# A change to a kernel

A Trainium2 kernel in Tile for eight cores. Each change is traced through the code before it is run; then its result is given, and at the end why.

## The reference

~~~python
import numpy as np
import jax
import jax.numpy as jnp
def _softmax(x, axis=-1):
    return jax.nn.softmax(x, axis=axis)
def _gelu(x):
    return jax.nn.gelu(x, approximate=True)
def _silu(x):
    return jax.nn.silu(x)
def _sigmoid(x):
    return jax.nn.sigmoid(x)
def _layernorm(x, axis=-1, eps=1e-05):
    m = jnp.mean(x, axis=axis, keepdims=True)
    v = jnp.var(x, axis=axis, keepdims=True)
    return (x - m) / jnp.sqrt(v + eps)
def _scatter_add(tgt, idx, src, axis=0):
    return tgt.at[idx].add(src)
def _segment_sum(src, seg, n):
    return jax.ops.segment_sum(src, seg, n)
kernel_name = 'mk_seq_preln_d1_jaxref_r8_290538'
def setup_float32(seed: int=0):
    np.random.seed(seed)
    _w = jnp.asarray
    def _L0_attn_setup():
        import jax, jax.numpy as jnp
        import numpy as np
        NUM_HEADS = 16
        EPS = 1e-06
        def _split_heads(t, h):
            b, s, d = t.shape
            return t.reshape(b, s, h, d // h).transpose(0, 2, 1, 3)
        key = jax.random.key(0)
        ks = jax.random.split(key, 6)
        b, s, d = (4, 512, 128)
        scale = 1.0 / np.sqrt(d)
        return {'x': jax.random.normal(ks[0], (b, s, d), dtype=jnp.float32), 'wq': jax.random.normal(ks[1], (d, d), dtype=jnp.float32) * scale, 'wk': jax.random.normal(ks[2], (d, d), dtype=jnp.float32) * scale, 'wv': jax.random.normal(ks[3], (d, d), dtype=jnp.float32) * scale, 'wo': jax.random.normal(ks[4], (d, d), dtype=jnp.float32) * scale, 'bo': jnp.zeros((d,), dtype=jnp.float32)}
    _L0_attn_in = _L0_attn_setup()
    def _L0_ffn_setup():
        import jax, jax.numpy as jnp
        import numpy as np
        S, B, H, F, E, K = (256, 2, 128, 256, 8, 2)
        def _moe_forward(hidden_states, router_w, w1, b1, w2, b2):
            s, b, h = hidden_states.shape
            T = s * b
            x = hidden_states.reshape(T, h)
            logits = jnp.einsum('th,eh->te', x, router_w)
            topk_logits, topk_idx = jax.lax.top_k(logits, K)
            probs = jax.nn.softmax(topk_logits, axis=-1)
            combine = jnp.zeros((T, E), dtype=x.dtype)
            combine = combine.at[jnp.arange(T)[:, None], topk_idx].add(probs.astype(x.dtype))
            hmid = jnp.einsum('th,efh->etf', x, w1) + b1[:, None, :]
            hmid = jax.nn.gelu(hmid, approximate=False)
            y = jnp.einsum('etf,ehf->eth', hmid, w2) + b2[:, None, :]
            out = jnp.einsum('eth,te->th', y, combine)
            return out.reshape(s, b, h)
        key = jax.random.key(0)
        ks = jax.random.split(key, 6)
        std = 0.02
        return {'hidden_states': jax.random.normal(ks[0], (S, B, H), dtype=jnp.float32), 'router_w': jax.random.normal(ks[1], (E, H), dtype=jnp.float32) * std, 'w1': jax.random.normal(ks[2], (E, F, H), dtype=jnp.float32) * (1.0 / np.sqrt(H)), 'b1': jnp.zeros((E, F), dtype=jnp.float32), 'w2': jax.random.normal(ks[3], (E, H, F), dtype=jnp.float32) * (1.0 / np.sqrt(F)), 'b2': jnp.zeros((E, H), dtype=jnp.float32)}
    _L0_ffn_in = _L0_ffn_setup()
    _d = {'L0_attn_x': _L0_attn_in['x'], 'L0_attn_wq': _L0_attn_in['wq'], 'L0_attn_wk': _L0_attn_in['wk'], 'L0_attn_wv': _L0_attn_in['wv'], 'L0_attn_wo': _L0_attn_in['wo'], 'L0_attn_bo': _L0_attn_in['bo'], 'L0_ffn_router_w': _L0_ffn_in['router_w'], 'L0_ffn_w1': _L0_ffn_in['w1'], 'L0_ffn_b1': _L0_ffn_in['b1'], 'L0_ffn_w2': _L0_ffn_in['w2'], 'L0_ffn_b2': _L0_ffn_in['b2']}
    _x0 = _d['L0_attn_x']
    _d['L0_attn_x'] = jax.random.normal(jax.random.fold_in(jax.random.key(0), 1), (4, 1024, 128), dtype=_x0.dtype)
    del _x0
    return _d
def reference_float32(L0_attn_x, L0_attn_wq, L0_attn_wk, L0_attn_wv, L0_attn_wo, L0_attn_bo, L0_ffn_router_w, L0_ffn_w1, L0_ffn_b1, L0_ffn_w2, L0_ffn_b2):
    def _L0_attn_ref(x, wq, wk, wv, wo, bo):
        import jax, jax.numpy as jnp
        import numpy as np
        NUM_HEADS = 16
        EPS = 1e-06
        def _split_heads(t, h):
            b, s, d = t.shape
            return t.reshape(b, s, h, d // h).transpose(0, 2, 1, 3)
        h = NUM_HEADS
        q = _split_heads(x @ wq.T, h)
        k = _split_heads(x @ wk.T, h)
        v = _split_heads(x @ wv.T, h)
        qf = jax.nn.elu(q) + 1.0
        kf = jax.nn.elu(k) + 1.0
        k_sum = jnp.sum(kf, axis=-2)
        denom = jnp.sum(qf * k_sum[:, :, None, :], axis=-1, keepdims=True) + EPS
        kv = jnp.einsum('bhsd,bhse->bhde', kf, v)
        q_kv = jnp.einsum('bhsd,bhde->bhse', qf, kv)
        out = q_kv / denom
        b, _, s, dh = out.shape
        out = out.transpose(0, 2, 1, 3).reshape(b, s, h * dh)
        return out @ wo.T + bo
    def _L0_ffn_ref(hidden_states, router_w, w1, b1, w2, b2):
        import jax, jax.numpy as jnp
        import numpy as np
        S, B, H, F, E, K = (256, 2, 128, 256, 8, 2)
        def _moe_forward(hidden_states, router_w, w1, b1, w2, b2):
            s, b, h = hidden_states.shape
            T = s * b
            x = hidden_states.reshape(T, h)
            logits = jnp.einsum('th,eh->te', x, router_w)
            topk_logits, topk_idx = jax.lax.top_k(logits, K)
            probs = jax.nn.softmax(topk_logits, axis=-1)
            combine = jnp.zeros((T, E), dtype=x.dtype)
            combine = combine.at[jnp.arange(T)[:, None], topk_idx].add(probs.astype(x.dtype))
            hmid = jnp.einsum('th,efh->etf', x, w1) + b1[:, None, :]
            hmid = jax.nn.gelu(hmid, approximate=False)
            y = jnp.einsum('etf,ehf->eth', hmid, w2) + b2[:, None, :]
            out = jnp.einsum('eth,te->th', y, combine)
            return out.reshape(s, b, h)
        return _moe_forward(hidden_states, router_w, w1, b1, w2, b2)
    x = L0_attn_x
    x = x + _L0_attn_ref(_layernorm(x, axis=-1), L0_attn_wq, L0_attn_wk, L0_attn_wv, L0_attn_wo, L0_attn_bo)
    x = x + _L0_ffn_ref(_layernorm(x, axis=-1), L0_ffn_router_w, L0_ffn_w1, L0_ffn_b1, L0_ffn_w2, L0_ffn_b2)
    return x
_drawn_inputs = setup_float32
def setup_float32(seed=0):
    import zlib
    import numpy as np
    out = dict(_drawn_inputs(seed))
    spreads = {'L0_attn_bo': (0.0, 0.1), 'L0_ffn_b1': (0.0, 0.1), 'L0_ffn_b2': (0.0, 0.1)}
    factors = {}
    for name, (base, spread) in spreads.items():
        noise = np.random.default_rng([zlib.crc32(name.encode()), seed]).standard_normal(out[name].shape)
        drawn = base * np.exp(spread * noise) if base else spread * noise
        out[name] = jnp.asarray(drawn.astype(out[name].dtype))
    for name, factor in factors.items():
        out[name] = (out[name] * factor).astype(out[name].dtype)
    return out
def setup_inputs():
    return {k: jnp.asarray(v).astype(jnp.bfloat16) for k, v in setup_float32(0).items()}
def reference(**inputs):
    out = reference_float32(**{k: v.astype(jnp.float32) for k, v in inputs.items()})
    return jax.tree.map(lambda v: v.astype(jnp.bfloat16), out)
~~~

## The kernel

This version passes the check below. Lines that stand in the diff are not repeated here, as marked.

~~~python
from concourse import mybir, bass
from concourse.replica_groups import get_cc_xor_peer_info
BF = mybir.dt.bfloat16
F32 = mybir.dt.float32
ACT = mybir.ActivationFunctionType
ALU = mybir.AluOpType
ENG = mybir.EngineType
def input_shard_spec():
    return {"L0_attn_x": (("core_a", "core_b"), None, None)}
def kernel(tc, ins, outs):
    nc = tc.nc
    out = outs[0]
    x = ins["L0_attn_x"]
    mult, add, sub, vmax, vmin = ALU.mult, ALU.add, ALU.subtract, ALU.max, ALU.min
    peh = nc.tensor.partition_id() % 2
    dvh = nc.vector.partition_id() % 2
    poh = nc.gpsimd.partition_id() % 2
    with (
        tc.sbuf_pool(name="const", bufs=1) as cp,
        tc.sbuf_pool(name="work", bufs=1) as wp,
        tc.sbuf_pool(name="gel", bufs=5) as gp,
        tc.psum_pool(name="psm", bufs=1) as pm,
    ):
        ov = out.rearrange("b s h -> (b s) h").rearrange("(r p j) h -> p r (j h)", r=8, p=128)
        every = wp.tile([128, 2, 8, 256], BF, name="every")
        ob = wp.tile([128, 2, 256], BF, name="ob")
        w1T = wp.tile([128, 16, 128], BF, name="w1T")
        w2T = wp.tile([128, 16, 128], BF, name="w2T")
        xm = wp.tile([128, 512], BF, name="xm")
        cB = wp.tile([128, 512], BF, name="cB")
        at = wp.tile([128, 512], BF, name="at")
        wT = wp.tile([128, 3, 128], BF, name="wT")
        cx = wp.tile([128, 32, 16], BF, name="cx")
        rdyn = wp.tile([128, 2], BF, name="rdyn")
        rdyn2 = wp.tile([128, 2], BF, name="rdyn2")
        order_region = tc.manual_schedule(engines={ENG.PE, ENG.DVE, ENG.Activation, ENG.Pool})
        order_region.__enter__()
        with tc.psum_pool(name="psa", bufs=1) as pa:
            xq = [wp.tile([128, 4, 128], BF, name=f"xq{k}") for k in (0, 1)]
            xv = x[0, :, :].rearrange("(g p j) h -> p g j h", g=2, j=4)
            wn = wp.tile([128, 4, 128], BF, name="wn")
            for k in (0, 1):
                nc.sync.dma_start(out=xq[k][:].rearrange("p (g j) h -> p g j h", g=2), in_=xv[:, :, 2 * k:2 * k + 2, :])
            nc.sync.dma_start(out=wn[:, 0, :], in_=ins["L0_attn_wk"][:, :])
            nc.scalar.add_instruction(mybir.InstLoadActFuncSet(
                name=nc.get_next_instruction_name(), act_func_set_id=6,
                engine=ENG.Activation, ins=[], outs=[]))
            for i, n in ((1, "wq"), (2, "wv"), (3, "wo")):
                nc.sync.dma_start(out=wn[:, i, :], in_=ins["L0_attn_" + n][:, :])
            w1n = wp.tile([128, 16, 128], BF, name="w1n")
            nc.sync.dma_start(out=w1n[:], in_=ins["L0_ffn_w1"][:, :, :].rearrange("e (q c) h -> (e q) c h", c=16))
            b1 = wp.tile([128, 16], BF, name="b1")
            nc.sync.dma_start(out=b1[:], in_=ins["L0_ffn_b1"][:, :].rearrange("e (q c) -> (e q) c", c=16))
            bo_col = wp.tile([128, 1], BF, name="bo_col")
            nc.sync.dma_start(out=bo_col[:], in_=ins["L0_attn_bo"][:].rearrange("(p o) -> p o", o=1))
            w2n = wp.tile([128, 8, 256], BF, name="w2n")
            rwn = wp.tile([128, 128], BF, name="rwn")
            nc.vector.memset(rwn[:], 0.0)
            nc.sync.dma_start(out=rwn[0:8, :], in_=ins["L0_ffn_router_w"][:, :])
            b2n = wp.tile([128, 128], BF, name="b2n")
            nc.vector.memset(b2n[:], 0.0)
            nc.sync.dma_start(out=b2n[0:8, :], in_=ins["L0_ffn_b2"][:, :])
            nc.sync.dma_start(out=w2n[:], in_=ins["L0_ffn_w2"][:, :, :].rearrange("e h f -> h e f"))
            bo_z = wp.tile([128, 128], BF, name="bo_z")
            nc.vector.memset(bo_z[:], 0.0)
            nc.sync.dma_start(out=bo_z[0:1, :], in_=ins["L0_attn_bo"][:].rearrange("(o p) -> o p", o=1))
            ones = cp.tile([128, 256], BF, name="ones")
            nc.vector.memset(ones[:], 1.0)
            mean = cp.tile([128, 1], BF, name="mean")
            nc.vector.memset(mean[:], 1.0 / 128)
            eps5 = cp.tile([128, 1], F32, name="eps5")
            nc.vector.memset(eps5[:], 1e-5)
            eps6 = cp.tile([128, 1], F32, name="eps6")
            nc.vector.memset(eps6[:], 1e-6)
# ... lines 75 to 82 stand in the diff
                (eng or nc.gpsimd).memset(t[:], off)
                def fin():
                    nc.gpsimd.affine_select(out=t[:], in_=t[:], compare_op=ALU.not_equal, fill=dia,
                                            base=0, pattern=[[-1, n]], channel_multiplier=1)
                return t, fin
            def band(t, n, width, chan):
                nc.gpsimd.affine_select(out=t[:], in_=t[:], compare_op=ALU.is_ge, fill=0.0,
                                        base=0, pattern=[[1, n]], channel_multiplier=-chan)
                nc.gpsimd.affine_select(out=t[:], in_=t[:], compare_op=ALU.is_ge, fill=0.0,
                                        base=width - 1, pattern=[[-1, n]], channel_multiplier=chan)
            ident, f_ident = diagm("ident", 0.0, 1.0)
            f_ident()
            cen, f_cen = diagm("cen", -1.0 / 128, 127.0 / 128, eng=nc.vector)
            nident, f_nident = diagm("nident", 0.0, -1.0, eng=nc.vector)
# ... lines 97 to 103 stand in the diff
            nc.gpsimd.memset(rdyn2[:, bass.ds(poh, 1)], 0.0)
            nc.gpsimd.affine_select(out=m16[:], in_=m16[:], compare_op=ALU.is_ge, fill=0.0,
                                    base=0, pattern=[[-8, 16]], channel_multiplier=1)
            nc.gpsimd.affine_select(out=m16[:], in_=m16[:], compare_op=ALU.is_ge, fill=0.0,
                                    base=7, pattern=[[8, 16]], channel_multiplier=-1)
            mask = cp.tile([128, 16, 8], BF, name="mask")
            nc.gpsimd.tensor_copy(out=mask[:], in_=m16[:].unsqueeze(2).to_broadcast([128, 16, 8]))
# ... lines 111 to 117 stand in the diff
                    nc.tensor.matmul(wu[:], ones[:, 0:128], ones[:], start=True, stop=True)
            nc.tensor.matmul(wu[:, 0:128], ones[:, 0:128], ones[:, bass.ds(peh * 128, 128)], start=True, stop=True)
            warm(2)
            def nudge():
                nc.tensor.matmul(wu[:, 0:64], ones[:, 0:128], ones[:, 0:64], start=True, stop=True)
            st = wp.tile([128, 8, 6], F32, name="st")
            mv = wp.tile([128, 8, 2], F32, name="mv")
            lv = wp.tile([128, 8], F32, name="lv")
            rs = wp.tile([128, 8], F32, name="rs")
            def loc(h, t):
                g = h if t < 4 else 1 - h
                return xq[(t % 4) // 2][:, bass.ds(g * 2 + t % 2, 1), :].rearrange("p a b -> p (a b)")
            def stats(g):
                def ag(j):
                    nc.vector.bn_aggr(out=mv[:, j, :], in_=st[:, j, :])
                for i in range(4):
                    j = 4 * g + i
                    nc.vector.bn_stats(out=st[:, j, :], in_=loc(dvh, j))
                    if i:
                        ag(j - 1)
                ag(4 * g + 3)
            def rstd(g):
                s = slice(4 * g, 4 * g + 4)
                nc.scalar.activation(out=lv[:, s], in_=mv[:, s, 1], func=ACT.Ln, bias=eps5[:], scale=1.0)
                nc.scalar.activation(out=rs[:, s], in_=lv[:, s], func=ACT.Exp, scale=-0.5)
            xT = wp.tile([128, 2, 512], BF, name="xT")
            xTps = []
            def xtrans(g, tiles):
                if len(xTps) == g:
                    xTps.append(pa.tile([128, 512], BF, name="xTp", tag=f"c{g}"))
                for i in tiles:
                    nc.tensor.transpose(xTps[g][:, i * 128:(i + 1) * 128], loc(peh, 4 * g + i), ident[:])
            krs = []
            def kraw(g):
                kp = pa.tile([128, 4, 128], F32, name="kp", tag=f"c{2 + g}")
                for i in range(4):
                    nc.tensor.matmul(kp[:, i, :], xT[:, g, i * 128:(i + 1) * 128], wT[:, 0, :], start=True, stop=True)
                krs.append(kp)
            xs = wp.tile([128, 8, 128], BF, name="xs")
            w10 = wp.tile([128, 16], BF, name="w10")
            def xscale(g):
                h2 = poh * 2 if g == 0 else (1 - poh) * 2
                for k in (0, 1):
                    s2 = slice(4 * g + 2 * k, 4 * g + 2 * k + 2)
                    nc.gpsimd.tensor_tensor(out=xs[:, s2, :], in0=xq[k][:, bass.ds(h2, 2), :],
                                            in1=rs[:, s2].unsqueeze(2).to_broadcast([128, 2, 128]), op=mult)
            ks = wp.tile([128, 2, 512], BF, name="ks")
            ke = wp.tile([128, 2, 512], BF, name="ke")
            kA = wp.tile([128, 8, 128], BF, name="kA")
            kB = wp.tile([128, 8, 128], BF, name="kB")
            def kscale(g):
                nc.vector.tensor_tensor(out=ks[:, g, :].rearrange("p (a b) -> p a b", a=4), in0=krs[g][:],
                                        in1=rs[:, 4 * g:4 * g + 4].unsqueeze(2).to_broadcast([128, 4, 128]), op=mult)
            def kexp(g):
                nc.scalar.activation(out=ke[:, g, :], in_=ks[:, g, :], func=ACT.Exp)
            def flat(t, g):
                return t[:, 4 * g:4 * g + 4, :].rearrange("p a b -> p (a b)")
            def krelu(g):
                nc.vector.tensor_scalar(out=flat(kB, g), in0=ks[:, g, :], scalar1=0.0, scalar2=None, op0=vmax)
            def kmin(g):
                nc.vector.tensor_scalar(out=flat(kA, g), in0=ke[:, g, :], scalar1=1.0, scalar2=None, op0=vmin)
            def gmm(g, src, first=False, last=False):
# ... lines 180 to 186 stand in the diff
                    w1p[g] = pm.tile([128, 4, 128], F32, name="w1p", tag=tag)
                t = w1p[g]
                for i in tiles:
                    c = 4 * g + i
                    nc.tensor.matmul(t[:, i, :], w1n[:, c, :], ident[:], start=True, stop=False)
                    nc.tensor.matmul(t[:, i, :], w10[:, c:c + 1].to_broadcast([128, 128]), nident[:], start=False, stop=True)
            def w1evac(g):
                nc.scalar.copy(out=w1T[:, 4 * g:4 * g + 4, :], in_=w1p[g][:])
            def w2trans(g, pool, tag, tiles=range(8), t=None):
                if t is None:
                    t = pool.tile([128, 8, 128], BF, name="w2p", tag=tag)
                for i in tiles:
                    nc.tensor.transpose(t[:, i, :], w2n[:, :, 8 * g + i::16], ident[:])
                return t
            def w2evac(g, t, lo_=0, hi_=8):
                nc.vector.tensor_copy(out=w2T[:, 8 * g + lo_:8 * g + hi_, :], in_=t[:, lo_:hi_, :])
            wTp = pm.tile([128, 4, 128], BF, name="wTp", tag="o0")
            wTr = wp.tile([128, 4, 128], BF, name="wTr")
            stats(0)
            stats(1)
            xtrans(0, (0, 1))
            warm(1)
            nc.tensor.transpose(wTp[:, 0, :], wn[:, 0, :], ident[:])
            nc.scalar.copy(out=wTr[:, 0, :], in_=wTp[:, 0, :])
            xtrans(0, (2, 3))
            warm(1)
            nc.scalar.copy(out=xT[:, 0, :], in_=xTps[0][:])
            wkc = pm.tile([128, 128], F32, name="wkc", tag="m0")
            nc.tensor.matmul(wkc[:], cen[:], wTr[:, 0, :], start=True, stop=True)
            nc.scalar.copy(out=wT[:, 0, :], in_=wkc[:])
            rstd(0)
            xscale(0)
            xtrans(1, range(4))
            nc.scalar.copy(out=xT[:, 1, :], in_=xTps[1][:])
            nudge()
            kraw(0)
            for i in (1, 2, 3):
                nc.tensor.transpose(wTp[:, i, :], wn[:, i, :], ident[:])
            rstd(1)
            nc.scalar.copy(out=wTr[:, 1:4, :], in_=wTp[:, 1:4, :])
            nc.gpsimd.tensor_copy(out=w10[:], in_=w1n[:, :, 0])
            nc.gpsimd.tensor_tensor(out=w1n[:, :, 0], in0=b1[:], in1=w10[:], op=add)
# ... lines 229 to 235 stand in the diff
            warm(1)
            kraw(1)
            kexp(0)
            krelu(0)
            x2s = []
            def x2pre(a):
                s = slice(a * 256, (a + 1) * 256)
                x2 = pa.tile([128, 256], F32, name="x2", tag=f"c{a}")
                nc.tensor.matmul(x2[:], cen[:], bo_col[:].to_broadcast([128, 256]), start=True, stop=False)
                nc.tensor.matmul(x2[:], cen[:], xT[:, 0, s], start=False, stop=False)
                x2s.append(x2)
            xsTp = pa.tile([128, 512], BF, name="xsTp", tag="c2")
            for j in range(4):
                nc.tensor.transpose(xsTp[:, j * 128:(j + 1) * 128], xs[:, j, :], ident[:])
            rwT = wp.tile([128, 8], BF, name="rwT")
            rwc = wp.tile([128, 2, 8], BF, name="rwc")
# ... lines 252 to 258 stand in the diff
                             wTr[:, 1:3, :].rearrange("p a b -> p (a b)"), start=True, stop=True)
            nc.scalar.copy(out=rwT[:], in_=misc[:, 256:264])
            nc.scalar.copy(out=wT[:, 1:3, :], in_=wqc[:])
            gtk = pm.tile([128, 129], F32, name="gT", tag="m0")
            gT, ksm = gtk[:, 0:128], gtk[:, 128:129]
            kscale(1)
            gmm(0, kB, first=True)
            kexp(1)
            xsT = wp.tile([128, 512], BF, name="xsT")
            nc.vector.tensor_copy(out=xsT[:], in_=xsTp[:])
            nc.tensor.matmul(misc[:, 264:272], cen[:], rwT[:], start=True, stop=True)
            w1trans(0, "o1")
            nc.scalar.copy(out=rwc[:, 0, :], in_=misc[:, 264:272])
            krelu(1)
            kmin(0)
            qps = []
            for a in (0, 1):
                qp = pa.tile([128, 256], F32, name="qp", tag=f"c{3 - a}")
                nc.tensor.matmul(qp[:], wT[:, 1, :], xsT[:, a * 256:(a + 1) * 256], start=True, stop=True)
                qps.append(qp)
            qe = wp.tile([128, 512], BF, name="qe")
            qm = wp.tile([128, 512], BF, name="qm")
            qf = wp.tile([128, 512], BF, name="qf")
            for a in (0, 1):
                s = slice(a * 256, (a + 1) * 256)
                nc.scalar.activation(out=qe[:, s], in_=qps[a][:], func=ACT.Exp)
            def qmin(a):
                s = slice(a * 256, (a + 1) * 256)
                nc.vector.tensor_scalar(out=qm[:, s], in0=qe[:, s], scalar1=1.0, scalar2=None, op0=vmin)
            def qsum(a):
                s = slice(a * 256, (a + 1) * 256)
                nc.vector.scalar_tensor_tensor(out=qf[:, s], in0=qps[a][:], scalar=0.0, in1=qm[:, s], op0=vmax, op1=add)
            gmm(1, kB)
            gmm(0, kA)
            w1evac(0)
            kmin(1)
            nc.vector.tensor_tensor(out=rwc[:, 1, :], in0=misc[:, 264:272], in1=rwc[:, 0, :], op=sub)
            gmm(1, kA, last=True)
            for i in (0, 1):
# ... lines 298 to 362 stand in the diff
                op = pm.tile([128, n], F32, name="op", tag=tag)
                nc.tensor.matmul(op[:], ident[:], xq[qs[0] // 2][:, bass.ds(peh * 2 + qs[0] % 2, len(qs)), :].rearrange("p a b -> p (a b)"),
                                 start=True, stop=False, skip_group_check=True)
                nc.tensor.matmul(op[:], ones[:, 0:128], bo_z[:].unsqueeze(1).to_broadcast([128, len(qs), 128]),
                                 start=False, stop=False, skip_group_check=True)
                for i, q in enumerate(qs):
                    ops[q] = op[:, i * 128:(i + 1) * 128]
                    nc.tensor.matmul(ops[q], at[:, q * 128:(q + 1) * 128], wTr[:, 3, :], start=False, stop=False, skip_group_check=True)
                return op
            w1evac(2)
            lv2 = wp.tile([128, 4], F32, name="lv2")
            r2 = wp.tile([128, 4], F32, name="r2")
            vr = pa.tile([128, 4], F32, name="vr", tag="c2")
            for j in range(4):
                nc.tensor.matmul(vr[:, j:j + 1], sq[:, j * 128:(j + 1) * 128], mean[:], start=True, stop=True)
            nc.scalar.activation(out=lv2[:], in_=vr[:], func=ACT.Ln, bias=eps5[:], scale=1.0)
            nc.scalar.activation(out=r2[:], in_=lv2[:], func=ACT.Exp, scale=-0.5)
            nc.scalar.add_instruction(mybir.InstLoadActFuncSet(
                name=nc.get_next_instruction_name(), act_func_set_id=10,
                engine=ENG.Activation, ins=[], outs=[]))
# ... lines 383 to 395 stand in the diff
            def router_tail(a):
                s2 = slice(2 * a, 2 * a + 2)
                nc.vector.scalar_tensor_tensor(
                    out=cx[:, 16 * a:16 * a + 16, :],
                    in0=th[:, s2, :].rearrange("p a b -> p (a b)").unsqueeze(2).to_broadcast([128, 16, 16]),
                    scalar=1.0,
                    in1=gsel[:, s2, :].rearrange("p a b -> p (a b)").unsqueeze(2).to_broadcast([128, 16, 16]),
                    op0=add, op1=mult)
            def router_cb(a):
                cBp = pm.tile([128, 256], F32, name="cBp", tag="m1")
                for i in (0, 1):
                    j = 2 * a + i
                    nc.tensor.matmul(cBp[:, i * 128:(i + 1) * 128],
                                     cx[:, 8 * j:8 * j + 8, :].rearrange("p a b -> p (a b)"), hident[:],
                                     start=True, stop=True)
                return cBp
            def router_ev(a, cBp):
                nc.vector.tensor_copy(out=cB[:, a * 256:(a + 1) * 256], in_=cBp[:])
            def dgm(j):
                nc.vector.tensor_scalar(out=dg[:, j, :], in0=ident[:], scalar1=r2[:, j:j + 1], scalar2=None, op0=mult)
            def rbe(rb, n):
                nc.tensor.matmul(rb[:, 0:n], e0[:], ones[:, 0:n], start=True, stop=False, skip_group_check=True)
            def rbm(rb, js):
                for i, j in enumerate(js):
                    nc.tensor.matmul(rb[:, i * 128:(i + 1) * 128], onesz[:], dg[:, j, :], start=False,
                                     stop=(i == len(js) - 1), skip_group_check=True)
            def xmm(rb, js):
# ... lines 423 to 428 stand in the diff
            rbe(rb1, 128)
            w2b = w2trans(1, pm, "o0", range(4))
            dgm(0)
# ... lines 432 to 493 stand in the diff
            rbm(rb2, (2, 3))
            xmm(rb2, (2, 3))
            down(0)
# ... lines 497 to 530 stand in the diff
            scale(7, (0, 4), nc.vector)
            nc.scalar.copy(out=ob[:, 1, 0:128], in_=ops[2])
            down(6)
            scale(7, (4, 6), nc.vector)
            scale(7, (6, 8), nc.vector)
            down(7)
            nc.scalar.copy(out=ob[:, 1, 128:256], in_=ops[3])
        order_region.__exit__(None, None, None)
        with tc.collective(replica_groups=[list(range(8))], shared_outs=[every[:]], sems=5) as cc:
            for arm in tc.SwitchCoreId([ENG.Pool, ENG.SP], n=128):
                r = arm.logical % 8
                base = arm.logical - r
                def nsem(ranks):
                    return sum(bin(get_cc_xor_peer_info(base + k, k).peer_dma_mask).count("1") for k in ranks)
                if r == 0:
                    cc.wait_entry_barrier(synchronizes=[every[:]])
                    nc.sync.dma_start(out=ov[:, 0, 0:256], in_=ob[:, 0, :])
                    cc.wait_inc(cc.sems[0], nsem(range(1, 8)), acquire=[every[:, 0]])
                    nc.sync.dma_start(out=ov[:, 1:8, 0:256], in_=every[:, 0, 1:8, :])
                    nc.sync.dma_start(out=ov[:, 0, 256:512], in_=ob[:, 1, :])
                    cc.wait_inc(cc.sems[1], nsem(range(1, 8)), acquire=[every[:, 1, :, 0:128]])
                    for k, (r0, r1) in enumerate(((1, 3), (3, 6), (6, 8))):
                        cc.wait_inc(cc.sems[2 + k], nsem(range(r0, r1)), acquire=[every[:, 1, r0:r1, 128:256]])
                        nc.sync.dma_start(out=ov[:, r0:r1, 256:512], in_=every[:, 1, r0:r1, :])
                else:
                    info = get_cc_xor_peer_info(arm.logical, r)
                    for sem, a, lo_, hi_ in ((0, 0, 0, 256), (1, 1, 0, 128), (2 + r // 3, 1, 128, 256)):
                        cc.remote_dma(every[:, a, r, lo_:hi_], ob[:, a, lo_:hi_], remote_sem=cc.sems[sem], pid=info.peer_pid,
                                      routing_id=info.peer_routing_id, dma_engine_mask=info.peer_dma_mask)
~~~

## The check

Each version is built for the chip and then run in the instruction-level simulator with its race detector on. The run must end, and the outputs must be finite and agree with the reference within bounds. A version can fail by a data race, a semaphore race, a deadlock, NaN or inf, wrong values, a read of memory that it has not written, or a refusal by the build. The simulator fills memory that was never written with NaN and refuses most reads of bytes that still belong to an earlier tile. Tile gives a tile its slot at its first write; tiles of one tag take their slots in the order in which the code first writes them, while other ready work may be reordered; a deadlock over slots is found when the kernel is built.

## Change 1, to the kernel above

~~~diff
--- before.py
+++ after.py
@@ -75,8 +75,7 @@
             onesz = cp.tile([128, 128], BF, name="onesz")
             nc.vector.memset(onesz[:], 1.0)
             nc.vector.memset(onesz[:, 0:1], 0.0)
-            ksb = wp.tile([128, 176], BF, name="ksb")
-            nc.vector.memset(ksb[:], 0.0)
+            ksb = wp.tile([128, 128], BF, name="ksb")
             e0 = cp.tile([128, 128], BF, name="e0")
             def diagm(name, off, dia, n=128, eng=None):
                 t = cp.tile([n, n], BF, name=name)
@@ -97,7 +96,6 @@
             m16 = cp.tile([128, 16], BF, name="m16")
             nc.vector.memset(m16[:], 1.0)
             nc.vector.memset(rdyn[:, bass.ds(dvh, 1)], 0.0)
-            selD = cp.tile([128, 512], BF, name="selD")
             selE = cp.tile([128, 128], BF, name="selE")
             f_cen()
             f_nident()
@@ -111,7 +109,6 @@
             maskf = mask[:].rearrange("p a b -> p (a b)")
             nc.gpsimd.memset(selE[:], 1.0 / 16)
             band(selE, 128, 16, 16)
-            nc.gpsimd.memset(selD[:], 1.0)
             wu = pm.tile([128, 256], F32, name="wu", tag="o1")
             def warm(n):
                 for _ in range(n):
@@ -180,7 +177,7 @@
                 for j in range(4 * g, 4 * g + 4):
                     f, l = first and j % 4 == 0, last and j % 4 == 3
                     nc.tensor.matmul(ksm, src[:, j, :], ones[:, 0:1], start=f, stop=l, skip_group_check=True)
-                    nc.tensor.matmul(gT, xs[:, j, :], src[:, j, :], start=f, stop=l, skip_group_check=True)
+                    nc.tensor.matmul(gT, xs[:, j, :], src[:, j, :], start=False, stop=l, skip_group_check=True)
             w1p = {}
             def w1trans(g, tag, tiles=range(4)):
                 if g not in w1p:
@@ -229,7 +226,6 @@
             xscale(1)
             nc.gpsimd.memset(e0[:], 0.0)
             nc.gpsimd.memset(e0[:, 0:1], 1.0 / 128)
-            band(selD, 512, 8, 8)
             hident, f_hident = diagm("hident", 0.0, 0.5)
             f_hident()
             kscale(0)
@@ -252,7 +248,8 @@
             rwm = wp.tile([128, 2, 8], BF, name="rwm")
             wocT = wp.tile([128, 128], BF, name="wocT")
             b2e = wp.tile([128, 128], BF, name="b2e")
-            misc = pm.tile([128, 280], F32, name="misc", tag="o0")
+            misc = pm.tile([128, 312], F32, name="misc", tag="o0")
+            lg = misc[:, 280:312].rearrange("p (a b) -> p a b", a=4)
             wqc = pm.tile([128, 2, 128], F32, name="wqc", tag="m1")
             nc.tensor.matmul(misc[:, 256:264], rwn[:], ident[:, 0:8], start=True, stop=True)
             nc.tensor.matmul(wqc[:].rearrange("p a b -> p (a b)"), cen[:],
@@ -298,65 +295,72 @@
                 nc.tensor.matmul(misc[:, 272:280], wn[:, 3, :], rwc[:, i, :], start=(i == 0), stop=(i == 1))
             nc.tensor.matmul(misc[:, 0:128], wn[:, 3, :], cen[:], start=True, stop=True)
             nc.tensor.matmul(misc[:, 128:256], selE[:], b2n[:], start=True, stop=True)
+            gTs = wp.tile([128, 128], BF, name="gTs")
+            nc.scalar.copy(out=gTs[:], in_=gT)
             nc.scalar.copy(out=wocT[:], in_=misc[:, 0:128])
             nc.scalar.copy(out=rwm[:, 0, :], in_=misc[:, 272:280])
-            nc.scalar.copy(out=b2e[:], in_=misc[:, 128:256])
             x2pre(0)
-            w1trans(1, "o1")
-            gTs = wp.tile([128, 128], BF, name="gTs")
             qmin(0)
             qsum(0)
             qmin(1)
-            nc.vector.tensor_tensor(out=ksb[:, 48:64], in0=m16[:], in1=ksm.to_broadcast([128, 16]), op=mult)
-            nc.vector.tensor_copy(out=gTs[:], in_=gT)
+            nc.vector.tensor_tensor(out=ksb[:], in0=maskf, in1=ksm.to_broadcast([128, 128]), op=mult)
             qsum(1)
+            dens = []
+            def denom(a):
+                den = pa.tile([128, 256], F32, name="den", tag=f"c{3 - a}")
+                nc.tensor.matmul(den[:], ksb[:], qf[:, a * 256:(a + 1) * 256], start=True, stop=True)
+                dens.append(den)
+            denom(0)
             kvp = pm.tile([128, 128], F32, name="kvp", tag="m1")
             nc.tensor.matmul(kvp[:], gTs[:], wT[:, 2, :], start=True, stop=True)
-            den = pm.tile([128, 128], F32, name="den", tag="m0")
-            for j in range(4):
-                nc.tensor.matmul(den[:], ksb[:, 48 - 16 * j:176 - 16 * j], qf[:, j * 128:(j + 1) * 128],
-                                 start=(j == 0), stop=(j == 3))
             x2pre(1)
+            denom(1)
+            w1trans(1, "o1")
             kvb = wp.tile([128, 128], BF, name="kvb")
             nc.vector.tensor_tensor(out=kvb[:], in0=kvp[:], in1=maskf, op=mult)
+            nc.vector.tensor_copy(out=b2e[:], in_=misc[:, 128:256])
             nc.vector.tensor_tensor(out=rwm[:, 1, :], in0=misc[:, 272:280], in1=rwm[:, 0, :], op=sub)
-            lnd = wp.tile([128, 128], F32, name="lnd")
-            rden = wp.tile([128, 128], BF, name="rden")
-            nc.scalar.activation(out=lnd[:], in_=den[:], func=ACT.Ln, bias=eps6[:], scale=1.0)
-            nc.scalar.activation(out=rden[:], in_=lnd[:], func=ACT.Exp, scale=-1.0)
-            nums = wp.tile([128, 512], F32, name="nums")
-            nps = []
-            for a in (0, 1):
-                num = pa.tile([128, 256], F32, name="num", tag="c2") if a == 0 else pm.tile([128, 256], F32, name="num", tag="m1")
-                nc.tensor.matmul(num[:], kvb[:], qf[:, a * 256:(a + 1) * 256], start=True, stop=True)
-                nps.append(num)
-            w2a = w2trans(0, pm, "o0")
-            nc.vector.tensor_copy(out=nums[:, 0:256], in_=nps[0][:])
-            nc.scalar.copy(out=nums[:, 256:512], in_=nps[1][:])
-            rdb = pa.tile([128, 512], F32, name="rdb", tag="c3")
-            for j in range(4):
-                nc.tensor.matmul(rdb[:, j * 128:(j + 1) * 128], selD[:, j * 128:(j + 1) * 128], rden[:], start=True, stop=True)
+            lnd = wp.tile([128, 512], F32, name="lnd")
+            rden = wp.tile([128, 512], F32, name="rden")
+            for a in (0, 1):
+                nc.scalar.activation(out=lnd[:, a * 256:(a + 1) * 256], in_=dens[a][:], func=ACT.Ln, bias=eps6[:], scale=1.0)
+            for a in (0, 1):
+                s = slice(a * 256, (a + 1) * 256)
+                nc.scalar.activation(out=rden[:, s], in_=lnd[:, s], func=ACT.Exp, scale=-1.0)
+            num = pm.tile([128, 512], F32, name="num", tag="m0")
+            for a in (0, 1):
+                s = slice(a * 256, (a + 1) * 256)
+                nc.tensor.matmul(num[:, s], kvb[:], qf[:, s], start=True, stop=True)
             w1evac(1)
+            w2a = w2trans(0, pa, "c3")
             w1trans(2, "m1")
             for a in (0, 1):
                 s = slice(a * 256, (a + 1) * 256)
-                nc.vector.tensor_tensor(out=at[:, s], in0=rdb[:, s], in1=nums[:, s], op=mult)
+                nc.vector.tensor_tensor(out=at[:, s], in0=num[:, s], in1=rden[:, s], op=mult)
             w2evac(0, w2a)
             sq = wp.tile([128, 512], BF, name="sq")
             hi = wp.tile([128, 512], BF, name="hi")
-            lg = pm.tile([128, 4, 8], F32, name="lg", tag="m0")
-            for a in (0, 1):
-                s = slice(a * 256, (a + 1) * 256)
-                nc.tensor.matmul(x2s[a][:], wocT[:], at[:, s], start=False, stop=True)
-                nc.scalar.activation(out=sq[:, s], in_=x2s[a][:], func=ACT.Square)
-                nc.vector.tensor_copy(out=hi[:, s], in_=x2s[a][:])
-                nc.gpsimd.memset(hi[0:1, s], 1.0)
             for j in range(4):
                 sj = slice(j * 128, (j + 1) * 128)
                 for i in (0, 1):
-                    nc.tensor.matmul(lg[:, j, 0:8], bo_col[:].to_broadcast([128, 128]), rwc[:, i, :], start=(i == 0), stop=False)
-                    nc.tensor.matmul(lg[:, j, 0:8], xT[:, 0, sj], rwc[:, i, :], start=False, stop=False)
-                    nc.tensor.matmul(lg[:, j, 0:8], at[:, sj], rwm[:, i, :], start=False, stop=(i == 1))
+                    nc.tensor.matmul(lg[:, j, :], bo_col[:].to_broadcast([128, 128]), rwc[:, i, :],
+                                     start=(i == 0 and j == 0), stop=False, skip_group_check=True)
+                    nc.tensor.matmul(lg[:, j, :], xT[:, 0, sj], rwc[:, i, :], start=False, stop=False, skip_group_check=True)
+            for a in (0, 1):
+                s = slice(a * 256, (a + 1) * 256)
+                nc.tensor.matmul(x2s[a][:], wocT[:], at[:, s], start=False, stop=True)
+                nc.scalar.activation(out=sq[:, s], in_=x2s[a][:], func=ACT.Square)
+                for j in (2 * a, 2 * a + 1):
+                    for i in (0, 1):
+                        nc.tensor.matmul(lg[:, j, :], at[:, j * 128:(j + 1) * 128], rwm[:, i, :], start=False,
+                                         stop=(i == 1), skip_group_check=True)
+            mx = wp.tile([128, 4, 8], F32, name="mx")
+            for j in range(4):
+                nc.vector.max(out=mx[:, j, :], in_=lg[:, j, :])
+            for a in (0, 1):
+                s = slice(a * 256, (a + 1) * 256)
+                nc.vector.tensor_copy(out=hi[:, s], in_=x2s[a][:])
+                nc.gpsimd.memset(hi[0:1, s], 1.0)
             ops = {}
             def opinit(qs, tag):
                 n = 128 * len(qs)
@@ -383,13 +387,10 @@
             w1trans(3, "o1")
             dg = wp.tile([128, 4, 128], BF, name="dg")
             ls = wp.tile([128, 4, 8], F32, name="ls")
-            mx = wp.tile([128, 4, 8], F32, name="mx")
             ms = wp.tile([128, 4], F32, name="ms")
             gsel = wp.tile([128, 4, 8], F32, name="gsel")
             lz = wp.tile([128, 4, 8], F32, name="lz")
             th = wp.tile([128, 4, 8], F32, name="th")
-            for j in range(4):
-                nc.vector.max(out=mx[:, j, :], in_=lg[:, j, :])
             def router_th():
                 nc.vector.tensor_tensor(out=lz[:], in0=ls[:], in1=r2[:].unsqueeze(2).to_broadcast([128, 4, 8]), op=mult)
                 nc.scalar.activation(out=th[:], in_=lz[:], func=ACT.Tanh, scale=0.5)
@@ -423,6 +424,10 @@
                 n = 128 * len(js)
                 s = slice(128 * js[0], 128 * js[0] + n)
                 nc.vector.tensor_tensor(out=xm[:, s], in0=rb[:, 0:n], in1=hi[:, s], op=mult)
+            nc.vector.tensor_tensor(out=ms[:], in0=mx[:, :, 0], in1=mx[:, :, 1], op=add)
+            nc.vector.tensor_tensor(out=gsel[:], in0=lg, in1=mx[:, :, 1:2].to_broadcast([128, 4, 8]), op=ALU.is_ge)
+            nc.vector.scalar_tensor_tensor(out=ls[:], in0=lg, scalar=2.0,
+                                           in1=ms[:].unsqueeze(2).to_broadcast([128, 4, 8]), op0=mult, op1=sub)
             rb0 = pa.tile([128, 256], F32, name="rb0", tag="c3")
             rb1 = pm.tile([128, 128], F32, name="rb1", tag="m1")
             rbe(rb0, 128)
@@ -432,62 +437,60 @@
             rbm(rb0, (0,))
             dgm(1)
             rbm(rb1, (1,))
+            router_th()
             w2trans(1, pm, "o0", range(4, 8), w2b)
-            nc.vector.tensor_tensor(out=gsel[:], in0=lg[:], in1=mx[:, :, 1:2].to_broadcast([128, 4, 8]), op=ALU.is_ge)
             xmm(rb0, (0,))
             xmm(rb1, (1,))
-            nc.vector.tensor_tensor(out=ms[:], in0=mx[:, :, 0], in1=mx[:, :, 1], op=add)
-            nc.vector.scalar_tensor_tensor(out=ls[:], in0=lg[:], scalar=2.0,
-                                           in1=ms[:].unsqueeze(2).to_broadcast([128, 4, 8]), op0=mult, op1=sub)
-            router_th()
-        with tc.psum_pool(name="psh", bufs=2, reuse_waits="tile") as ph:
-            hps = {}
-            def fill(i, p=(0, 8)):
-                qd, hh = order[i]
-                if p[0] == 0:
-                    hps[i] = ph.tile([128, 8, 128], F32, name="hp", tag="hp")
-                for c in range(*p):
-                    nc.tensor.matmul(hps[i][:, c, :], w1T[:, 8 * hh + c, :], xm[:, qd * 128:(qd + 1) * 128], start=True, stop=True)
-            def opb2(qs):
-                for q in qs:
-                    nc.tensor.matmul(ops[q], cB[:, q * 128:(q + 1) * 128], b2e[:], start=False, stop=False, skip_group_check=True)
-            ges, gss = {}, {}
-            def gelu(i, p=(0, 8)):
-                if p[0] == 0:
-                    ges[i] = gp.tile([128, 8, 128], BF, name="ge_")
-                nc.scalar.activation(out=ges[i][:, p[0]:p[1], :], in_=hps[i][:, p[0]:p[1], :], func=ACT.Gelu)
-            def scale(i, p, eng):
-                qd = order[i][0]
-                if p[0] == 0:
-                    gss[i] = gp.tile([128, 8, 128], BF, name="gs")
-                n = p[1] - p[0]
-                eng.tensor_tensor(out=gss[i][:, p[0]:p[1], :], in0=ges[i][:, p[0]:p[1], :],
-                                  in1=cB[:, qd * 128:(qd + 1) * 128].unsqueeze(1).to_broadcast([128, n, 128]), op=mult)
-            def scales(i):
-                scale(i, (0, 6), nc.vector)
-                scale(i, (6, 8), nc.gpsimd)
-            def down(i, p=(0, 8)):
-                qd, hh = order[i]
-                for c in range(*p):
-                    nc.tensor.matmul(ops[qd], gss[i][:, c, :], w2T[:, 8 * hh + c, :], start=False,
-                                     stop=(hh == 1 and c == 7), skip_group_check=True)
-            order = [(0, 0), (1, 0), (0, 1), (1, 1), (2, 0), (2, 1), (3, 0), (3, 1)]
-            fill(0, (0, 4))
-            gelu(0, (0, 4))
-            fill(0, (4, 8))
-            gelu(0, (4, 8))
+        order = [(0, 0), (1, 0), (0, 1), (1, 1), (2, 0), (2, 1), (3, 0), (3, 1)]
+        hps, ges, gss = {}, {}, {}
+        def fill(i, hp, p=(0, 8)):
+            qd, hh = order[i]
+            hps[i, p] = hp
+            for c in range(*p):
+                nc.tensor.matmul(hp[:, c - p[0], :], w1T[:, 8 * hh + c, :], xm[:, qd * 128:(qd + 1) * 128], start=True, stop=True)
+        def gelu(i, p=(0, 8)):
+            if p[0] == 0:
+                ges[i] = gp.tile([128, 8, 128], BF, name="ge_")
+            nc.scalar.activation(out=ges[i][:, p[0]:p[1], :], in_=hps[i, p][:], func=ACT.Gelu)
+        def opb2(qs):
+            for q in qs:
+                nc.tensor.matmul(ops[q], cB[:, q * 128:(q + 1) * 128], b2e[:], start=False, stop=False, skip_group_check=True)
+        def scale(i, p, eng):
+            qd = order[i][0]
+            if p[0] == 0:
+                gss[i] = gp.tile([128, 8, 128], BF, name="gs")
+            n = p[1] - p[0]
+            eng.tensor_tensor(out=gss[i][:, p[0]:p[1], :], in0=ges[i][:, p[0]:p[1], :],
+                              in1=cB[:, qd * 128:(qd + 1) * 128].unsqueeze(1).to_broadcast([128, n, 128]), op=mult)
+        def scales(i):
+            scale(i, (0, 6), nc.vector)
+            scale(i, (6, 8), nc.gpsimd)
+        def down(i, p=(0, 8)):
+            qd, hh = order[i]
+            for c in range(*p):
+                nc.tensor.matmul(ops[qd], gss[i][:, c, :], w2T[:, 8 * hh + c, :], start=False,
+                                 stop=(hh == 1 and c == 7), skip_group_check=True)
+        def halves(pool, i):
+            for k in (0, 1):
+                hp = pool.tile([128, 4, 128], F32, name="hph", tag=f"hp{k}")
+                fill(i, hp, (4 * k, 4 * k + 4))
+                gelu(i, (4 * k, 4 * k + 4))
+        def whole(pool, i):
+            fill(i, pool.tile([128, 8, 128], F32, name="hp", tag="hp"))
+            gelu(i)
+        with tc.psum_pool(name="psf", bufs=1, reuse_waits="tile") as pf:
+            halves(pf, 0)
+            whole(pf, 1)
+            router_tail(0)
             nc.vector.tensor_copy(out=w1T[:, 12:16, :], in_=w1p[3][:])
-            fill(1)
-            gelu(1)
-            router_tail(0)
             cBp = {}
             cBp[0] = router_cb(0)
             dgm(2)
             dgm(3)
             router_ev(0, cBp[0])
             op01 = opinit((0, 1), "o1")
-            fill(2)
-            gelu(2)
+        with tc.psum_pool(name="psh", bufs=2, reuse_waits="tile") as ph:
+            whole(ph, 2)
             scales(0)
             rb2 = pm.tile([128, 256], F32, name="rb2", tag="m1")
             rbe(rb2, 256)
@@ -497,34 +500,29 @@
             scales(1)
             router_tail(1)
             w2evac(1, w2b)
-            fill(3)
-            gelu(3)
+            whole(ph, 3)
             down(1)
             opb2((0, 1))
             scales(2)
             cBp[1] = router_cb(1)
             router_ev(1, cBp[1])
-            fill(4)
-            gelu(4)
+            whole(ph, 4)
             down(2)
             scales(3)
-            fill(5)
-            gelu(5)
+            whole(ph, 5)
             opinit((2,), "o0")
             opinit((3,), "m0")
             down(3, (0, 4))
             scales(4)
-            fill(6)
-            gelu(6)
+            whole(ph, 6)
             down(3, (4, 8))
             nc.vector.tensor_copy(out=ob[:, 0, :], in_=op01[:])
             opb2((2, 3))
             down(4, (0, 4))
             scales(5)
-            fill(7, (0, 4))
-            gelu(7, (0, 4))
-            fill(7, (4, 8))
-            gelu(7, (4, 8))
+        with tc.psum_pool(name="psl", bufs=1, reuse_waits="tile") as pl:
+            pl.tile([128, 8, 128], F32, name="pad", tag="pad")
+            halves(pl, 7)
             down(4, (4, 8))
             down(5)
             scales(6)
~~~

### Trace

1. Hunks in order.
   - `ksb` becomes [128,128] and its memset goes.
   - `selD`, its memset and its band go.
   - `gT` matmuls get `start=False` (tag m0).
   - `misc` grows to 312 columns and holds `lg` at 280:312 (tag o0).
   - The middle block: `gTs` moves to ACT, `b2e` to DVE. `den` becomes two [128,256] tiles on c3 and c2. `num` is one bank on m0, `w2a` goes to c3, and `rdb`/`nums` go. `lg` uses one start. `mx` moves up, and `hi` comes after it.
   - `ms`, `gsel`, `ls` move before `rb0`; `router_th` moves up.
   - Pools `psf`, `psh`, `psl` replace the single `psh`; `hps` is keyed by (i, p); tile 0 and tile 7 use half tiles; `pad` is new.

2. Does `gT` with `start=False` add onto stale `wkc`, which used m0 columns 0:128? For g=0 with `first`, j=0, the `ksm` matmul just before has `start=True`. The tile is [128,129] F32, 516 bytes, one bank. The Trainium skill's PSUM page states that the first-matmul flag clears the written bits of the whole 2 KiB bank on the written quadrants; `ksm` writes all 128 partitions. So gT at j=0 overwrites and sets bits; at j=1 both add; at j=7 of the last pass (kA, g=1) both add. The four passes are kB g0, kB g1, kA g0, kA g1, and only the first starts. The old second start cleared `ksm`'s bit after j=0, dropping one kB tile of eight from the key sum; the new form keeps it.

3. Is `lg` sound inside the `misc` bank? Its start at j=0, i=0 clears bits of that bank, not data. By then the `misc[:, 272:280]` group has stopped, and nothing in `misc` outside `lg` accumulates later. j=0, i=0: bo overwrites, xT adds. j=0, i=1: both add. j=1, i=0: the bit is clear, so overwrite. j=3 is alike. The `at` matmuls then add for i=0 and 1. Each slice gets six terms, as before. The bias, x and attention terms are the same operands.

4. Can PE write `lg` while DVE or ACT reads `misc`? The readers `b2e`, `rwm` and `wocT` precede in the code, and Tile serialises two engines on one bank of a tile. These readers need only `misc` and earlier data, so PE's wait ends.

5. Is o0 reused before `lg` is finished? `w2b = w2trans(1, pm, "o0", range(4))` comes after `gsel` and `ls`, the last `lg` readers, in the new order. DVE reaches those needing only `mx`, `lg` and `ms`, none of which waits on `w2b`. It closes.

6. Denominator algebra. `ksb = maskf * ksm` gives entry [k,d] = ksum[k] when k//8 == d//8. `den[d,t]` sums this against `qf[k,t]`, so every row of a head carries that head's denominator. Ln with eps6, then Exp with -1, gives 1/den in [128,512]. `at = num * rden` has one PSUM input. The selD broadcast becomes unneeded. `ksb` is fully written now, so losing its memset leaves no unwritten byte. `maskf` is written by Pool long before.

7. Slot chains, with PE order x2pre(0), denom(0), kvp, x2pre(1), denom(1), w1trans(1), num, w2a, w1trans(2).
   - c3: kp1, qp0, den0, w2a, rb0. den0 waits for the exp of qp0 and `qsum(0)`; DVE runs qmin0, qsum0, qmin1, ksb, qsum1 before `kvb`, none needing den0.
   - c2: kp0, xsTp, qp1, den1, vr. den1 waits for `qsum(1)`, ahead of `kvb` on DVE.
   - w2a waits for the Ln of den0, which precedes `w1evac(1)` on ACT.
   - m0: wkc, gtk, num, later op 3. num waits for the `gTs` and `ksb` reads, both early.
   - m1: wqc, kvp, w1p2, rb1, cBp. w1p2 waits for `kvb`.
   - o1: w1p0, w1p1, w1p3, op01. `w1trans(3)` waits for `w1evac(1)`.
   No cycle appears.

8. DVE tail: at0, at1, w2evac(0), then `mx`, which needs all `lg` matmuls; these need `at` only. `hi` follows, then the Pool memset of row 0 tracked after it. x2 slots c0/c1 stay until `hi` is read. PE's `vr` needs `sq` from ACT, not `hi`. No wait loops back.

9. Activation tables: the `Ln` and `Exp` calls precede load 10; `router_th`'s Tanh is emitted after that load and after `r2`. Its inputs `ls` and `r2` are written earlier in the code.

10. FFN pools. `psf`: hp0 and hp1 one bank each, hp two, in total four beside pm's four (o0, o1, m0, m1). `psh`: two slots of two banks. `psl`: pad two, plus hp0 and hp1. Each sum is eight banks. First trip: `halves(pf, 0)` fills c 0..3 into hp[:, 0..3], key (0,(0,4)); gelu reads that key; then c 4..7 with index c-4. Middle: `whole(ph, 3)` uses key (3,(0,8)) on both sides. Last: `halves(pl, 7)`; `ges[7]` is allocated at p[0]==0 and both halves are written before `scale(7, ...)`.

11. Does tile 2 read `w1T[12:16]` before it is written? order[2] is (0,1), chunks 8..15; the DVE copy from `w1p[3]` is written in the `psf` block, before `whole(ph, 2)`. Tiles 0 and 1 have hh=0 and use chunks 0..7. op01 on o1 follows that copy. `rb2`, dgm(2) and dgm(3) stay before `rbm(rb2, (2, 3))`.

12. `pad` is never written or read. Nothing reads NaN through it, and the tile takes a slot at its first write, which never comes. Whether tag space is reserved changes only which banks hp0 and hp1 use; both layouts fit. How the build treats an untouched tile is not stated.

13. Legality: `gTs` and `b2e` leave PSUM by ACT and DVE; no Pool operand is PSUM. `gsel` and `ls` have one PSUM input. `max` over 8 columns is as before. SBUF growth: lnd and rden add under 4 KiB, while nums (2 KiB) and selD (1 KiB) go.

14. Weighing: no certain fault was found. The riskiest new access is the `gT` accumulation without its own start, closed by the `ksm` matmul with `start=f` issued just before it in the same bank. The unwritten `pad` leaves a small doubt at build. The forecast is that it runs and agrees.

Verdict before the run: it passes the check (chance of passing: 83 in 100).

### Result

The version passed the check.

## Why change 1 passed

A near version gave wrong values:

~~~text
AssertionError: relative error 4.537704e-01 > 2e-2
assert 0.4537704011871971 < 0.02
~~~

From that version to this one:

~~~diff
--- before.py
+++ after.py
@@ -178,5 +178,5 @@
                     f, l = first and j % 4 == 0, last and j % 4 == 3
                     nc.tensor.matmul(ksm, src[:, j, :], ones[:, 0:1], start=f, stop=l, skip_group_check=True)
-                    nc.tensor.matmul(gT, xs[:, j, :], src[:, j, :], start=f, stop=l, skip_group_check=True)
+                    nc.tensor.matmul(gT, xs[:, j, :], src[:, j, :], start=False, stop=l, skip_group_check=True)
             w1p = {}
             def w1trans(g, tag, tiles=range(4)):
@@ -345,5 +345,5 @@
                 for i in (0, 1):
                     nc.tensor.matmul(lg[:, j, :], bo_col[:].to_broadcast([128, 128]), rwc[:, i, :],
-                                     start=(i == 0), stop=False, skip_group_check=True)
+                                     start=(i == 0 and j == 0), stop=False, skip_group_check=True)
                     nc.tensor.matmul(lg[:, j, :], xT[:, 0, sj], rwc[:, i, :], start=False, stop=False, skip_group_check=True)
             for a in (0, 1):
~~~

The PSUM skill page gives the rule: a starting matmul clears the written bits of its whole bank, here on all four quadrants, and a later non-starting matmul overwrites where the bit is clear.

Change 1 puts the `lg` slices in one bank of `misc` and moves the `at` matmuls into a second loop, so all four groups are open together. `start=(i == 0 and j == 0)` clears once; each slice then gathers six terms.

With the near version's `start=(i == 0)`, the starts at j=1, 2 and 3 clear the bits of earlier slices, whose groups are still open. The first `at` matmul then overwrites slices 0, 1 and 2, losing their `bo_col` and `xT` terms; only slice 3 survives. Wrong logits pick wrong experts, the likely source of 4.537704e-01; the message names no line. The earlier kernel started once per j too, but ran all six matmuls of one j before the next start.

The near version's `gT` start also cleared the `ksm` bit, so j=1 overwrote the j=0 `kB` sum: one of eight tiles lost. The earlier kernel has that line and passed, so it alone hardly explains the error. No run of either hunk alone is shown.

On a chip. No chip run of this version is shown, and a pass in the simulator leaves that open.

The trace in hindsight. The forecast was right. Step 3 decided it, with step 2 for the same rule in `gT`; step 14 ranks `gT` riskiest, though the heavier loss sits in `lg`.

Step 7, "o1: w1p0, w1p1, w1p3, op01": `wu` comes first on o1; m1 likewise also holds `rb2` and a second `cBp`. No cycle follows.

Step 8, "these need `at` only": the `lg` matmuls also read `bo_col`, `xT`, `rwc` and `rwm`, all written earlier. Its "until `hi` is read" is loose: the x2 slots are held until the Square and the copy into `hi` have read them, not until `hi` itself is read.

The recounted 3328 bytes of net growth for `lnd` and `rden` fit step 13. Step 12 left the builder's treatment of `pad` open; the pass settles that the build accepts it.

To carry over. When accumulation groups come to share a PSUM bank, or their matmuls are split over two loops, list every start in that bank in issue order. Check that none falls between the first and last matmul of another open group on the same quadrants.
